# A change to a kernel

A Trainium2 kernel in raw Bass. Each change is traced through the code before it is run; then its result is given, and at the end why.

## The inputs

From the reference program:

~~~python
kernel_name = 'mk_gnn_resnorm_d2_gnn_r32_5546b2'
~~~

The reference program's inputs, by name, type and shape:

~~~text
x: float32 [3125, 128]
src: int32 [53125]
dst: int32 [53125]
edge_type_8: int32 [53125]
L0_gnn_W_w: float32 [8, 128, 128]
L0_gnn_W_al: float32 [8, 128, 128]
L0_gnn_W_ar: float32 [8, 128, 128]
L0_gnn_W_res: float32 [128, 128]
L0_gnn_b_res: float32 [128]
L1_gnn_W1: float32 [128, 128]
L1_gnn_b1: float32 [128]
L1_gnn_g1: float32 [128]
L1_gnn_be1: float32 [128]
L1_gnn_W2: float32 [128, 128]
L1_gnn_b2: float32 [128]
L1_gnn_g2: float32 [128]
L1_gnn_be2: float32 [128]
L1_gnn_W3: float32 [128, 128]
L1_gnn_b3: float32 [128]
~~~

## The kernel

This version passes the check below. Parts that the changes do not touch are left out, as marked.

~~~python
import concourse.bass as bass
from concourse import mybir
from contextlib import ExitStack, contextmanager
import numpy as np
F32 = mybir.dt.float32
F16 = mybir.dt.float16
I32 = mybir.dt.int32
ALU = mybir.AluOpType
ACT = mybir.ActivationFunctionType
AX = mybir.AxisListType
P = 128
N = 3125
F = 128
E = 53125
T = 8
EPS = 1e-5
NB = (N + P - 1) // P
LAST = N - (NB - 1) * P
NPAD = NB * P
SLOTS = T + 1
KT = (E + P - 1) // P
KG = KT + NB + 1
EB = 4
ER = KT // EB
EW = EB * P
ETAIL = E - (ER - 1) * EW
CH = 448
NCH = 7
DW = NCH * CH
NOWHERE = 4095
RING = 4
ROUNDS = (NB - 1) // RING
TB = E // N
MARGIN = 5
GW = 16
GB = P // GW
NG = DW // GW
GH = NG // 2
GR = 32
GROWS = 12
GE = GR * GROWS
GT = GE // P
KW = NB * GW
CROWS = (KT * P + GE) // GR
NTHR = 9
BATCH = [(0, 5), (5, 9), (9, 13), (13, 17)]
OHS = 6
AHS = 4
JR = 6
JP = 3
S1 = 17
def constants():
# ... lines 53 to 62 left out
    for b in range(EB):
        k = EB * p + b
        j, i = k // TB, k % TB
        low = i < MARGIN
# ... lines 67 to 76 left out
class Chain:
    def __init__(self, eng, sem):
        self.eng, self.sem, self.n, self.at = eng, sem, 0, 0
    def step(self, ins):
        self.n += 1
        ins.then_inc(self.sem, 1)
        self.eng.wait_ge(self.sem, self.at + self.n)
    @contextmanager
    def rounds(self, first, last, per):
        n0 = self.n
        with self.eng.Fori(first, last) as i:
            self.at = (i - first) * per if first else i * per
            yield i
        assert self.n - n0 == per, (self.n - n0, per)
        self.n = n0 + (last - first) * per
        self.at = 0
def build(nc, x, src, dst, etype, W_w, W_res, b_res, W1, b1, g1, be1, W2, b2, g2, be2, W3, b3, const, out):
    ctx = ExitStack()
    with ctx:
        def sb(name, shape, dt):
            return ctx.enter_context(nc.sbuf_tensor(name, shape, dt))
        def sem(name):
            return ctx.enter_context(nc.semaphore(name))
        table = nc.dram_tensor("node_table", (NPAD, SLOTS * F), F32, kind="Internal").ap()
        table_rows = table.rearrange("n (t f) -> (n t) f", f=F)
        y_dram = nc.dram_tensor("y_rows", (NPAD, F), F32, kind="Internal").ap()
        x1_dram = nc.dram_tensor("x1_rows", (NPAD, F), F32, kind="Internal").ap()
        packed = nc.dram_tensor("packed_edges", (CROWS, GR), I32, kind="Internal").ap()
        ident = sb("ident", [P, P], F32)
        ident16 = sb("ident16", [P, P], F16)
        ones = sb("ones", [P, P], F32)
        eps = sb("eps", [P, 1], F32)
        iota16 = sb("iota16", [P, KW], F16)
        Wc = sb("Wc", [P, 3, F], F32)
        cols = sb("cols", [P, 7], F32)
        scl = sb("scl", [P, 16], F32)
        row_col = sb("row_col", [P, TB * NB], I32)
        rel_col = sb("rel_col", [P, KT], F32)
        lo_col = sb("lo_col", [P, GT, NG], F16)
        key_col = sb("key_col", [P, GT, NG], F16)
        disC = sb("disC", [P, NB], F32)
        dcc = sb("dcc", [P, NB], F32)
        small = sb("small", [P, 24], F32)
        vall = sb("vall", [P, 8], F32)
        flag = sb("flag", [P, 1], I32)
        valid = sb("valid", [P, 1], F32)
        bst = sb("bst", [P, 8, 6], F32)
        mv = sb("mv", [P, 4, 2], F32)
        sd = sb("sd", [P, 8], F32)
        gs = sb("gs", [P, 2], F32)
        mx = sb("mx", [P, 8], F32)
        Yhl = sb("Yhl", [P, NB, 2 * P], F16)
        U = sb("U", [P, 8 * F], F32)
        def u(a, n=1):
            return U[:, a * F:(a + n) * F]
        w1t, w2t, w3t, w4t, xs1, rs1, ob1, hb1 = (u(a) for a in range(8))
        ring6 = U[:, 0:JR * F].rearrange("p (a f) -> p a f", f=F)
        R = sb("R", [P, 6400], F32)
        S = R[:, 0:NPAD]
        disB = R[:, NPAD:2 * NPAD]
        land = R[:, 0:TB * F].rearrange("p (t f) -> p t f", f=F)
        at = TB * F
        ghl = R[:, at:at + TB * 130].bitcast(F16).rearrange("p (t w) -> p t w", w=260)
        at += TB * 130
        oh = R[:, at:at + OHS * P].bitcast(F16).rearrange("p (t w) -> p t w", w=2 * P)
        at += OHS * P
        aoh = R[:, at:at + AHS * (P + KW) // 2].bitcast(F16).rearrange("p (t w) -> p t w", w=P + KW)
        assert at + AHS * (P + KW) // 2 <= 6400
        A = sb("A", [P, NB, DW], F16)
        Aflat = A[:, :, :].rearrange("p s d -> p (s d)")
# ... lines 147 to 184 left out
        acc = ctx.enter_context(nc.psum_tensor("acc", [P, NCH, 512], F32))
        pst = ctx.enter_context(nc.psum_tensor("pst", [P, 4, P], F32))
        s_const = sem("s_const")
# ... lines 188 to 192 left out
        s_idx = sem("s_idx")
# ... lines 194 to 201 left out
        s_gc = sem("s_gc")
        s_viol = sem("s_viol")
        s_vsum = sem("s_vsum")
        s_flag = sem("s_flag")
# ... lines 206 to 213 left out
        s_tw = [sem(f"s_tw{b}") for b in range(RING)]
        s_vq = sem("s_vq")
        s_pass = sem("s_pass")
        block = ctx.enter_context(nc.Block())
        def blk(c):
            return bass.ds(c * P, P)
# ... lines 220 to 224 left out
        def rounds_of(b):
            return ROUNDS + (b == 0)
        def chunk(c):
            return bass.ds(c * CH, CH)
# ... lines 229 to 261 left out
        def agg_pool(pool, q):
            name, k = stages[q]
            rows = table_rows if name == "l0" else y_dram
            with pool.Fori(0, k // 2) as i:
                for b in range(2):
# ... lines 267 to 269 left out
                    pool.indirect_dma_start(out=gath[:, b, :], out_offset=None, in_=rows[:, :],
                                            in_offset=bass.IndirectOffsetOnAxis(ap=islot[:, b:b + 1], axis=0)
# ... lines 272 to 287 left out
        def agg_pe(pe, q):
# ... lines 289 to 296 left out
            with pe.Fori(0, k // 2) as i:
                for b in range(2):
# ... lines 299 to 301 left out
                    lhs = ones[:] if name == "deg" else gath[:, b, :]
# ... lines 303 to 308 left out
        def general_sp(sp):
            for b in range(RING):
                sp.sem_inc(g_st[b], 16)
            def residual(first, l0):
                def body(c, i, b):
                    sp.wait_ge(g_used, first + c + 1)
                    rows = LAST if isinstance(c, int) else P
                    if l0:
                        sp.dma_start(xs[0:rows, b, :], x[bass.ds(c * P, rows), :]).then_inc(g_res[b], 16)
                        sp.dma_start(rs[:, b, :], table[blk(c), T * F:SLOTS * F]).then_inc(g_res[b], 16)
                    else:
                        sp.dma_start(xs[:, b, :], x1_dram[blk(c), :]).then_inc(g_res[b], 16)
                return body
            def result(stage, dram):
                def body(c, i, b):
                    sp.wait_ge(g_blk, NB * stage + c + 1)
                    rows = LAST if dram is out and isinstance(c, int) else P
                    sp.dma_start(dram[bass.ds(c * P, rows), :], ob[0:rows, b, :]).then_inc(g_st[b], 16)
                return body
            agg_done(sp, 0)
            for first, stage, l0, dram in ((0, 0, True, x1_dram), (NB, 5, False, out)):
                load, put = residual(first, l0), result(stage, dram)
# ... lines 331 to 354 left out
        def general_act(act):
# ... lines 356 to 359 left out
            def copy_block(stage, func, bias=None, scale=None):
                def body(c, i, b):
                    act.wait_ge(g_tr, NB * stage + c + 1)
                    act.sem_inc(s_pass, 1)
                    kw = {} if bias is None else dict(bias=bias, scale=scale)
                    nc.scalar.activation(hb[:, b, :], gS[:, blk(c)], func, **kw).then_inc(g_hb, 1)
# ... lines 366 to 377 left out
            first = copy_block(1, ACT.Copy)
# ... lines 379 to 391 left out
            for j in range(4):
                if j == 0:
                    body = copy_block(2 + j, ACT.Copy)
                elif j < 3:
                    act.wait_ge(g_bn, j)
                    body = copy_block(2 + j, ACT.Relu, gs[:, 1:2], gs[:, 0:1])
                else:
                    body = copy_block(2 + j, ACT.Relu, cols[:, 6:7], 1.0)
                act.wait_ge(g_tr, RING + NB * (2 + j))
                over_blocks(act, body)
                if j < 2:
                    for c in range(NCH):
                        act.wait_ge(g_drain, NCH * (2 + j) + c + 1)
                        nc.scalar.activation(gS[:, chunk(c)], gS[:, chunk(c)], ACT.Identity,
                                             bias=cols[:, 3 * j:3 * j + 1], scale=1.0).then_inc(g_bias, 1)
# ... lines 407 to 411 left out
            first = copy_block(6, ACT.Identity, cols[:, 6:7], 1.0)
# ... lines 413 to 418 left out
        def general_dve(dve):
# ... lines 420 to 437 left out
            def write_out(c, b, stored, nblk):
                dve.wait_ge(g_st[b], stored)
                nc.vector.tensor_scalar(ob[:, b, :], w3t, mv[:, 0, 0:1], sd[:, 1:2], ALU.subtract,
                                        ALU.mult).then_inc(g_blk, 1)
                dve.wait_ge(g_blk, nblk + c + 1)
            def l0_block(c, i, b):
# ... lines 444 to 446 left out
                nc.vector.tensor_scalar(w1t, w4t, 0.0, None, ALU.min).then_inc(g_exp, 1)
                vq.step(nc.vector.scalar_tensor_tensor(w3t, w4t, 0.0, xs[:, b, :], ALU.max, ALU.add))
                dve.sem_inc(g_used, 1)
# ... lines 450 to 458 left out
            for j in range(4):
                def y_block(c, i, b):
                    dve.wait_ge(g_tr, RING + NB * (2 + j) + c + 1)
                    dve.wait_ge(g_st[b], 16 * ((j + 1) * rounds_of(b) + i) + 16)
                    nc.vector.tensor_scalar(ob[:, b, :], pst[:, b % 2, :], disC[:, bass.ds(c, 1)], None,
                                            ALU.mult).then_inc(g_blk, 1)
# ... lines 465 to 467 left out
                for c in range(NCH):
                    nc.vector.tensor_tensor(gS[:, chunk(c)], acc[:, c, 0:CH], gB[:, chunk(c)],
                                            ALU.mult).then_inc(g_drain, 1)
                if j < 2:
                    for c in range(NCH):
                        dve.wait_ge(g_bias, NCH * j + c + 1)
# ... lines 474 to 476 left out
                    nc.vector.bn_aggr(mv[:, 0, :], bst[:, 0:NCH, :].rearrange("p c s -> p (c s)")).then_inc(g_var, 1)
                    dve.wait_ge(g_var, nvar + 2)
                    nvar += 2
                    batch_norm(vq, j).then_inc(g_bn, 1)
            def fin_block(c, i, b):
                dve.wait_ge(g_tr, RING + NB * 6 + c + 1)
                dve.wait_ge(g_res[b], 32 * rounds_of(b) + 16 * i + 16)
                vq.step(nc.vector.tensor_tensor(w3t, pst[:, b % 2, :], xs[:, b, :], ALU.add))
                dve.sem_inc(g_used, 1)
# ... lines 486 to 491 left out
        def general_pe(pe):
            pe.wait_ge(g_const, 1)
            agg_pe(pe, 0)
            pe.sem_inc(g_tr, RING)
            def dis_block(c, i, b):
                pe.wait_ge(g_hb, c + 1)
                pe.wait_ge(g_blk2, c + 1)
                nc.tensor.transpose(pst[:, b % 2, :], hb[:, b, :], ident[:]).then_inc(g_tr, 1)
# ... lines 500 to 502 left out
            def l0_block(c, i, b):
                pe.wait_ge(g_hb, NB + c + 1)
                nc.tensor.transpose(pst[:, b % 2, :], hb[:, b, :], ident[:]).then_inc(g_tr, 1)
                pe.wait_ge(g_blk, c + 1)
                nc.tensor.transpose(pst[:, 2 + b % 2, :], ob[:, b, :], ident[:]).then_inc(g_tr2, 1)
            over_blocks(pe, l0_block)
            pe.wait_ge(g_back, NB)
            for j in range(4):
                def y_block(c, i, b):
                    pe.wait_ge(g_hb, NB * (2 + j) + c + 1)
                    pe.wait_ge(g_blk, NB * (j + 1) + c)
                    nc.tensor.matmul(pst[:, b % 2, :], hb[:, b, :], Wc[:, min(j, 2), :], start=True,
                                     stop=True).then_inc(g_tr, 1)
                over_blocks(pe, y_block)
                agg_pe(pe, 2 + j)
            def fin_block(c, i, b):
                pe.wait_ge(g_hb, NB * 6 + c + 1)
                pe.wait_ge(g_blk, NB * 5 + c)
                nc.tensor.transpose(pst[:, b % 2, :], hb[:, b, :], ident[:]).then_inc(g_tr, 1)
            over_blocks(pe, fin_block)
        def batch_norm(vq, j):
            vq.step(nc.vector.reciprocal(sd[:, 1:2], sd[:, 0:1]))
            vq.step(nc.vector.tensor_tensor(gs[:, 0:1], sd[:, 1:2], cols[:, 3 * j + 1:3 * j + 2], ALU.mult))
            vq.step(nc.vector.tensor_tensor(sd[:, 1:2], mv[:, 0, 0:1], gs[:, 0:1], ALU.mult))
            return nc.vector.tensor_tensor(gs[:, 1:2], cols[:, 3 * j + 2:3 * j + 3], sd[:, 1:2], ALU.subtract)
        def nc_scale(vq, rows, at, n):
            b = small[:, 12:12 + n]
            vq.step(nc.vector.reduce_max(b, rows, axis=AX.X))
            vq.step(nc.vector.tensor_scalar(b, b, 1e-30, None, ALU.max))
# ... lines 532 to 547 stand in the diff
                sp.sem_inc(s_tw[b], 16)
            def load_x(c, count, b):
                rows = LAST if isinstance(c, int) and c == NB - 1 else P
                sp.dma_start(xs[0:rows, b, :], x[bass.ds(c * P, rows), :]).then_inc(s_xin[b], 16)
            for b in range(RING):
                load_x(b, 0, b)
            sp.wait_ge(s_const, 1)
            full = (ER - 1) * EW
            for j, v in enumerate((src, dst, etype)):
                sp.dma_start(e_int[0:ER - 1, j, :], v[0:full].rearrange("(p e) -> p e", e=EW)).then_inc(s_e, 16)
                sp.dma_start(e_int[ER - 1:ER, j, 0:ETAIL], v[full:E].rearrange("(a e) -> a e", a=1)).then_inc(s_e, 16)
            sp.dma_start(n_next[0:ER - 2, :], dst[EW:full].rearrange("(p e) -> p e", e=EW)[:, 0:2]).then_inc(s_e, 16)
            sp.dma_start(n_next[ER - 2:ER - 1, :], dst[full:full + 2].rearrange("(p e) -> p e", e=2)).then_inc(s_e, 16)
            sp.wait_ge(s_pack, 1)
            rows = KT * P // GR
            sp.dma_start(packed[0:rows, :].rearrange("(p r) e -> p (r e)", r=EW // GR), e_pack[0:ER, :]).then_inc(s_packed, 16)
            sp.dma_start(packed[rows:CROWS, :], g_t[0:CROWS - rows, 0:GR]).then_inc(s_packed, 16)
            def store(c, i, b):
                sp.wait_ge(s_ev_a, c + 3)
                sp.dma_start(table[blk(c), :], trow[:, b, :]).then_inc(s_tw[b], 16)
            with sp.Fori(0, ROUNDS - 1) as i:
                for b in range(RING):
                    store(i * RING + b, i, b)
                    sp.wait_ge(s_xfree, i * RING + b + 1)
                    load_x((i + 1) * RING + b, i + 1, b)
            for b in range(RING):
                store((ROUNDS - 1) * RING + b, ROUNDS - 1, b)
                if b == 0:
# ... lines 576 to 584 left out
        def _(pool):
# ... lines 586 to 588 left out
            nc.gpsimd.memset(e_int[:, 2, :], 0).then_inc(s_const, 1)
            nc.gpsimd.memset(ident[:], 0.0).then_inc(s_const, 1)
            pool.wait_ge(s_const, 2)
            nc.gpsimd.affine_select(out=ident[:], in_=ident[:], compare_op=ALU.not_equal, fill=1.0, base=0,
                                    pattern=[[-1, P]], channel_multiplier=1).then_inc(s_const, 1)
# ... lines 594 to 604 left out
            nc.gpsimd.iota(iota16[:], pattern=[[1, KW]], base=0, channel_multiplier=0,
                           allow_small_or_imprecise_dtypes=True).then_inc(s_const, 1)
            pool.wait_ge(s_gidx, 1)
            pool.wait_ge(s_packed, 32)
            for h in range(2):
                for m in range(GROWS):
                    at = h * GE + m * GR
                    pool.indirect_dma_start(out=g_e[0:GH, at:at + GR], out_offset=None, in_=packed[:, :],
                                            in_offset=bass.IndirectOffsetOnAxis(ap=g_idx[0:GH, h, m:m + 1], axis=0)
                                            ).then_inc(s_gf, 16)
            for b in range(RING):
                pool.wait_ge(s_tw[b], 16 * rounds_of(b) + 16)
# ... lines 617 to 622 left out
        def _(act):
            act.sem_inc(s_ev_a, 2)
            act.dma_start(Ww.rearrange("k (t f) -> k t f", t=T), W_w.rearrange("t k f -> k t f")).then_inc(s_w, 16)
# ... lines 626 to 628 left out
            for j, w in enumerate((W1, W2, W3)):
                act.dma_start(Wc[:, j, :], w).then_inc(s_w, 16)
            for j, v in enumerate((b1, g1, be1, b2, g2, be2, b3)):
                act.dma_start(cols[:, j:j + 1], v.rearrange("(f a) -> f a", a=1)).then_inc(s_w, 16)
            act.wait_ge(s_const, 4)
            act.dma_start(x_all[:, 0:NB - 1, :], x[0:(NB - 1) * P, :].rearrange("(c p) f -> p c f", p=P)).then_inc(s_xall, 16)
            act.dma_start(x_all[0:LAST, NB - 1, :], x[(NB - 1) * P:N, :]).then_inc(s_xall, 16)
            def turned(c, b):
                act.wait_ge(s_xt, c + 1)
                nc.scalar.copy(hb[:, b, :], pst[:, b, :]).then_inc(s_xTs, 1)
                act.sem_inc(s_xfree, 1)
            def rows_out(c, i, b):
                act.wait_ge(s_mm1, c + 1)
                act.wait_ge(s_tw[b], 16 * i + 16)
# ... lines 643 to 663 left out
        def stt(*a, **k):
            return nc.vector.scalar_tensor_tensor(*a, **k)
        def magnitude(o, i):
            return nc.vector.tensor_scalar(o.bitcast(I32), i.bitcast(I32), 0x7FFFFFFF, None, ALU.bitwise_and)
        @block.vector
        def _(dve):
# ... lines 670 to 672 left out
            dve.wait_ge(s_const, 4)
# ... lines 674 to 682 left out
            stt(e_pack[0:ER], d, 4096.0, n, ALU.mult, ALU.add).then_inc(s_pack, 1)
# ... lines 684 to 687 left out
            nc.vector.tensor_tensor(as_tiles(ef[:, 3, :]), as_tiles(ef[:, 1, :]), per_tile(base),
                                    ALU.subtract).then_inc(s_ef, 1)
# ... lines 690 to 700 left out
            v.then_inc(s_idx, 1)
# ... lines 702 to 720 left out
            nc.vector.reduce_sum(small[:, 2:3], vall[:], axis=AX.X).then_inc(s_viol, 1)
# ... lines 722 to 728 left out
            dve.sem_inc(s_bnd, 1)
            dve.wait_ge(s_bnp, 2)
            vq.step(nc.vector.tensor_copy(small[:, 5:6], acc[:, 6, 4:5]))
            nc.vector.tensor_scalar(e_f[:, 0, 0:F], Wmax, small[:, 5:6], None, ALU.mult)
            magnitude(e_f[:, 0, F:4 * F], Wc[:, :, :].rearrange("p j f -> p (j f)"))
            for j in range(2):
                magnitude(small[:, 6 + j:7 + j], cols[:, 3 * j + 1:3 * j + 2])
                v = magnitude(small[:, 8 + j:9 + j], cols[:, 3 * j + 2:3 * j + 3])
            vq.step(v)
            vq.step(stt(small[:, 10:12], small[:, 6:8], 1.01 * N ** 0.5, small[:, 8:10], ALU.mult, ALU.add))
            nc.vector.tensor_scalar(e_f[:, 0, F:2 * F], e_f[:, 0, F:2 * F], 1.01 * F ** 0.5, None, ALU.mult)
            for j in range(2):
                w = e_f[:, 0, (2 + j) * F:(3 + j) * F]
                v = nc.vector.tensor_scalar(w, w, small[:, 10 + j:11 + j], None, ALU.mult)
            v.then_inc(s_bnd, 1)
            dve.wait_ge(s_bnp, 3)
            nc_scale(vq, acc[:, 6, :].rearrange("p (q f) -> p q f", f=F), 0, 4)
            dve.wait_ge(s_gf, 16 * 2 * GROWS)
            e, t, a, b, cc = g_e[0:GH], g_t[0:GH], g_a[0:GH], g_b[0:GH], g_c[0:GH]
            vq.step(nc.vector.tensor_scalar(t, e, 12, None, ALU.logical_shift_right))
            for h in range(2):
                v = nc.vector.tensor_scalar(a[:, h * GE:(h + 1) * GE], t[:, h * GE:(h + 1) * GE],
                                            cst[0:GH, 1 + h:2 + h], None, ALU.subtract)
            vq.step(v)
            vq.step(nc.vector.tensor_scalar(b, a, float(GW), None, ALU.is_ge))
            nc.vector.tensor_scalar(cc, a, 0.0, float(GW - 1), ALU.max, ALU.min)
            vq.step(nc.vector.tensor_scalar(t, e, 4095, 7, ALU.bitwise_and, ALU.logical_shift_right))
            vq.step(stt(b, a, 0.0, b, ALU.is_lt, ALU.add))
            vq.step(stt(cc, b, 1024.0, cc, ALU.mult, ALU.add))
            vq.step(stt(a, t, float(GW), cc, ALU.mult, ALU.add))
# ... lines 759 to 765 stand in the diff
            with dve.Else():
                general_dve(dve)
        @block.tensor
        def _(pe):
            pe.wait_ge(s_const, 4)
            pe.wait_ge(s_ef, 1)
            for j in range(4):
                for b in range(EB):
                    m = nc.tensor.transpose(acc[:, j, b * ER:(b + 1) * ER], e_f[0:ER, j, b * P:(b + 1) * P],
                                            ident[0:ER, 0:ER])
            m.then_inc(s_et, 1)
            pe.wait_ge(s_w, 16 * 14)
            def turn(c, count, b):
                pe.wait_ge(s_xin[b], 16 * count + 16)
                if not isinstance(c, int) or c:
                    pe.wait_ge(s_xTs, c)
                nc.tensor.transpose(pst[:, b, :], xs[:, b, :], ident[:]).then_inc(s_xt, 1)
            def products(c, i, b):
                pe.wait_ge(s_xTs, c + 1)
                pe.wait_ge(s_ev_a, c + 1)
                k = 3 * (b % 2)
                for h in range(2):
                    nc.tensor.matmul(acc[:, k + h, 0:512], hb[:, b, :], Ww[:, h * 512:(h + 1) * 512], start=True,
                                     stop=True)
                nc.tensor.matmul(acc[:, k + 2, 0:F], hb[:, b, :], Wres, start=True, stop=False)
                nc.tensor.matmul(acc[:, k + 2, 0:F], ones[0:1, :], bres[0:1, :], start=False,
                                 stop=True).then_inc(s_mm1, 1)
# ... lines 793 to 797 left out
            pe.wait_ge(s_idx, 1)
# ... lines 799 to 813 left out
            nc.tensor.transpose(acc[0:1, 6, 8:8 + P], small[:, 3:4], ident[:]).then_inc(s_bnp, 1)
            pe.wait_ge(s_bnd, 2)
            nc.tensor.matmul(acc[:, 6, 4:5], ones[0:1, :], small[0:1, 4:5], start=True, stop=True).then_inc(s_bnp, 1)
            pe.wait_ge(s_bnd, 3)
            nc.tensor.matmul(acc[:, 6, 0:512], ones[:], e_f[:, 0, :], start=True, stop=True).then_inc(s_bnp, 1)
# ... lines 819 to 827 left out
            nc.tensor.matmul(acc[:, 6, 4:5], ones[:], small[:, 2:3], start=True, stop=True).then_inc(s_vsum, 1)
            pe.wait_ge(s_gc, 1)
# ... lines 830 to 855 left out
~~~

## The check

Each version is built for the chip and then run in the instruction-level simulator with its race detector on. The run must end, and the outputs must be finite and agree with the reference within bounds. A version can fail by a data race, a semaphore race, a deadlock, NaN or inf, wrong values, a read of memory that it has not written, or a refusal by the build. The simulator fills memory that was never written with NaN and refuses most reads of bytes that still belong to an earlier tile. The race detector takes semaphore waits and drains, with what follows from them, as order. Queue order serves between TensorE's matmuls and transposes, except in the row-tile case below; on another engine it does not order a compute instruction's write after an earlier compute instruction's read, whatever the distance. It also counts as data races, when nothing orders them, two engines on one PSUM bank and 32-partition quadrant, reads included; two matmuls from different row tiles of one tiling mode into one bank and quadrant; and two Pool instructions in which different Q7 cores both read or both write the same 16 partitions, the cores being counted from each operand's start partition. A wait on an engine's compute instruction covers its earlier compute instructions. Most reads of SBUF or PSUM bytes last written under another tensor's name are refused, padding included.

## Change 1, to the kernel above

~~~diff
--- before.py
+++ after.py
@@ -532,16 +532,483 @@
             vq.step(nc.vector.tensor_scalar(b.bitcast(I32), b.bitcast(I32), 0x7F800000, None, ALU.bitwise_and))
             vq.step(nc.vector.tensor_scalar(scl[:, 8 + at:8 + at + n], b, 2.0 ** -14, None, ALU.mult))
             vq.step(nc.vector.reciprocal(scl[:, at:at + n], scl[:, 8 + at:8 + at + n]))
+        k_start = sem("k_start")
+        k_ix = sem("k_ix")
+        k_ld = [sem(f"k_ld{q}") for q in range(4)]
+        k_hi = sem("k_hi")
+        k_lo = sem("k_lo")
+        k_oh = sem("k_oh")
+        k_pt = sem("k_pt")
+        k_ao = sem("k_ao")
+        k_pa = sem("k_pa")
+        k_pg = sem("k_pg")
+        k_av = sem("k_av")
+        k_acc = sem("k_acc")
+        k_ldm = sem("k_ldm")
+        k_used = sem("k_used")
+        k_z = sem("k_z")
+        k_ex = sem("k_ex")
+        k_var = sem("k_var")
+        k_sq = sem("k_sq")
+        k_ob = sem("k_ob")
+        k_x1s = sem("k_x1s")
+        k_tx = sem("k_tx")
+        k_hbx = sem("k_hbx")
+        k_y = sem("k_y")
+        k_yh = sem("k_yh")
+        k_yl = sem("k_yl")
+        k_js = sem("k_js")
+        k_jd = sem("k_jd")
+        k_jh = sem("k_jh")
+        k_jf = sem("k_jf")
+        k_dcc = sem("k_dcc")
+        k_ch = sem("k_ch")
+        k_se = sem("k_se")
+        k_sb = sem("k_sb")
+        k_bv = sem("k_bv")
+        k_bs = sem("k_bs")
+        k_bn = sem("k_bn")
+        k_mx = sem("k_mx")
+        k_p1 = sem("k_p1")
+        k_x1l = sem("k_x1l")
+        k_fa = sem("k_fa")
+        k_ft = sem("k_ft")
+        k_fv = sem("k_fv")
+        k_fs = sem("k_fs")
+        k_fo = sem("k_fo")
+        k_out = [sem(f"k_out{b}") for b in range(2)]
+        islot_q = sb("islot_q", [P, TB], I32)
+        HALF = MARGIN
+        L0B = 7 - 1
+        NGR = (NB + 3) // 4
+        x1a = Yhl[:, 0:S1, :].rearrange("p c f -> p (c f)").bitcast(F32).rearrange("p (c f) -> p c f", f=F)
+        x1b = Aflat[:, 0:(NB - S1) * 2 * F].bitcast(F32).rearrange("p (c f) -> p c f", f=F)
+        wabs = sb("wabs", [P, F], F32)
+        wf = Aflat[:, DW:DW + 4 * 512].bitcast(F32).rearrange("p (a w) -> p a w", a=2)
+        of = Aflat[:, 2 * DW:2 * DW + 4 * 512].bitcast(F32).rearrange("p (a w) -> p a w", a=2)
+        mvf = sb("mvf", [P, 2, 4, 2], F32)
+        sdf = sb("sdf", [P, 2, 4], F32)
+        def batches(last):
+            return BATCH[:2] if last else BATCH
+        def tiles_of(last, q):
+            a, e = batches(last)[q]
+            return a, min(e, KT - TB * (NB - 1)) if last else e
+        def over_rounds(eng, body, vq=None, per=0):
+            body(0, True, False)
+            if vq is None:
+                with eng.Fori(1, NB - 1) as j:
+                    body(j, False, False)
+            else:
+                with vq.rounds(1, NB - 1, per) as j:
+                    body(j, False, False)
+            body(NB - 1, False, True)
+        def bank_of(j):
+            return j % 2
+        def bank(b):
+            return b if isinstance(b, int) else bass.ds(b, 1)
+        def quick_pool(pool):
+            pool.wait_ge(s_idx, 1)
+            def gathers(j, first, last):
+                for q in range(len(batches(last))):
+                    pool.wait_ge(k_ix, 4 * j + q + 1)
+                    pool.sem_inc(s_pass, 1)
+                    a, e = tiles_of(last, q)
+                    for i in range(a, e):
+                        pool.indirect_dma_start(out=land[:, i, :], out_offset=None, in_=table_rows[:, :],
+                                                in_offset=bass.IndirectOffsetOnAxis(ap=islot_q[:, i:i + 1], axis=0)
+                                                ).then_inc(k_ld[q], 16)
+            over_rounds(pool, gathers)
         def quick_sp(sp):
-            sp.wait_ge(s_const, 1)
-        def quick_pool(sp):
-            sp.wait_ge(s_const, 1)
-        def quick_act(sp):
-            sp.wait_ge(s_const, 1)
-        def quick_dve(sp, vq):
-            sp.wait_ge(s_const, 1)
-        def quick_pe(sp):
-            sp.wait_ge(s_const, 1)
+            sp.sem_inc(k_x1s, 16)
+            for b in range(RING):
+                sp.wait_ge(s_tw[b], 16 * rounds_of(b) + 16)
+            def load(m):
+                sp.wait_ge(k_used, m + 1)
+                rows = LAST if isinstance(m, int) and m == NB - 1 else P
+                sp.dma_start(xs1[0:rows], x[bass.ds(m * P, rows), :]).then_inc(k_ldm, 16)
+                sp.dma_start(rs1, table[blk(m), T * F:SLOTS * F]).then_inc(k_ldm, 16)
+            def store(m):
+                sp.wait_ge(k_ob, m + 1)
+                sp.dma_start(x1_dram[blk(m), :], ob1).then_inc(k_x1s, 16)
+            load(0)
+            with sp.Fori(0, NB - 2) as m:
+                load(m + 1)
+                store(m)
+            load(NB - 1)
+            store(NB - 2)
+            store(NB - 1)
+            sp.wait_ge(k_p1, 1)
+            sp.wait_ge(k_x1s, 16 * NB + 16)
+            sp.dma_start(x1a, x1_dram[0:S1 * P, :].rearrange("(c p) f -> p c f", p=P)).then_inc(k_x1l, 16)
+            sp.dma_start(x1b, x1_dram[S1 * P:NPAD, :].rearrange("(c p) f -> p c f", p=P)).then_inc(k_x1l, 16)
+            for g in range(NGR):
+                sp.wait_ge(k_fo, g + 1)
+                if g < NGR - 1:
+                    sp.dma_start(out[g * 512:(g + 1) * 512, :].rearrange("(c p) f -> p c f", p=P),
+                                 of[:, g % 2, :].rearrange("p (c f) -> p c f", f=F)).then_inc(k_out[g % 2], 16)
+                else:
+                    sp.dma_start(out[g * 512:N, :], of[0:LAST, g % 2, 0:F]).then_inc(k_out[g % 2], 16)
+            for b in range(2):
+                sp.wait_ge(k_out[b], 16 * ((NGR + 1 - b) // 2))
+        def quick_act(act):
+            for b in range(RING):
+                act.wait_ge(s_tw[b], 16 * rounds_of(b) + 16)
+            act.wait_ge(k_start, 1)
+            def finish_exp(m):
+                act.wait_ge(k_z, m + 1)
+                nc.scalar.activation(w2t, w1t, ACT.Exp).then_inc(k_ex, 1)
+            def finish_roots(m):
+                act.wait_ge(k_var, m + 1)
+                nc.scalar.activation(sd[:, 0:1], mv[:, 0, 1:2], ACT.Sqrt, bias=eps[:], scale=1.0)
+                nc.scalar.activation(sd[:, 1:2], small[:, 20:21], ACT.Sqrt).then_inc(k_sq, 1)
+            def finish_y(m):
+                act.wait_ge(k_tx, m + 1)
+                nc.scalar.copy(hb1, acc[:, 4, 0:F]).then_inc(k_hbx, 1)
+                act.wait_ge(k_y, m + 1)
+                act.sem_inc(s_pass, 1)
+                nc.scalar.activation(Yhl[:, bass.ds(m, 1), 0:F], acc[:, 5:6, 0:F], ACT.Copy,
+                                     scale=dcc[:, bass.ds(m, 1)]).then_inc(k_yh, 1)
+            def work(j, first, last):
+                n = len(batches(last))
+                for q in range(n):
+                    for gi in (2 * q, 2 * q + 1):
+                        act.wait_ge(k_pg, GB * j + gi + 1)
+                        act.sem_inc(s_pass, 1)
+                        nc.scalar.activation(A[:, :, bass.ds(j * P + GW * gi, GW)],
+                                             acc[:, 2 + gi % 2, 0:KW].rearrange("p (s r) -> p s r", r=GW),
+                                             ACT.Copy).then_inc(k_av, 1)
+                    a, e = tiles_of(last, q)
+                    full = BATCH[q][1] - BATCH[q][0]
+                    act.wait_ge(k_ld[q], 16 * (full * j + e - a))
+                    if not first:
+                        act.wait_ge(k_pt, TB * (j - 1) + BATCH[q][1])
+                    nc.scalar.activation(ghl[:, a:e, 0:F], land[:, a:e, :], ACT.Copy,
+                                         scale=scl[:, 0:1]).then_inc(k_hi, 1)
+                    if not first and q == 1:
+                        finish_exp(j - 1)
+                    if not first and q == min(2, n - 1):
+                        finish_roots(j - 1)
+                if not first:
+                    finish_y(j - 1)
+            over_rounds(act, work)
+            finish_exp(NB - 1)
+            finish_roots(NB - 1)
+            finish_y(NB - 1)
+            act.sem_inc(k_jf, 1)
+            for q in range(4):
+                def apply(n, slot):
+                    act.wait_ge(k_jd, NB * q + n + 1)
+                    act.sem_inc(s_pass, 1)
+                    bias, scale = (gs[:, 1:2], gs[:, 0:1]) if q < 3 else (cols[:, 6:7], 1.0)
+                    nc.scalar.activation(ring6[:, slot, :], S[:, blk(n)], ACT.Relu, bias=bias,
+                                         scale=scale).then_inc(k_js, 1)
+                def high(n):
+                    act.wait_ge(k_jd, JR + NB * q + n + 1)
+                    act.sem_inc(s_pass, 1)
+                    if q == 0:
+                        nc.scalar.activation(disB[:, blk(n)], pst[:, 0, :], ACT.Copy).then_inc(k_jf, 1)
+                    else:
+                        nc.scalar.activation(Yhl[:, bass.ds(n, 1), 0:F], pst[:, 0:1, :], ACT.Copy,
+                                             scale=dcc[:, bass.ds(n, 1)]).then_inc(k_jh, 1)
+                if q == 0:
+                    high(0)
+                    with act.Fori(1, NB) as n:
+                        high(n)
+                else:
+                    if q < 3:
+                        act.wait_ge(k_bn, q)
+                    else:
+                        act.wait_ge(k_se, NCH * q)
+                    apply(0, 0)
+                    with act.Fori(0, (NB - 1) // JR) as i:
+                        for m in range(JR):
+                            apply(i * JR + m + 1, (m + 1) % JR)
+                            if m == 0:
+                                act.wait_ge(k_dcc, q)
+                            high(i * JR + m)
+                    high(NB - 1)
+                if q < 2:
+                    for c in range(NCH):
+                        act.wait_ge(k_se, NCH * q + c + 1)
+                        nc.scalar.activation(S[:, chunk(c)], S[:, chunk(c)], ACT.Identity,
+                                             bias=cols[:, 3 * q:3 * q + 1], scale=1.0).then_inc(k_sb, 1)
+                    act.wait_ge(k_bv, q + 1)
+                    nc.scalar.activation(sd[:, 0:1], mv[:, 0, 1:2], ACT.Sqrt, bias=eps[:], scale=1.0).then_inc(k_bs, 1)
+            def roots(g):
+                w = min(4, NB - 4 * g)
+                act.wait_ge(k_fv, g + 1)
+                nc.scalar.activation(sdf[:, g % 2, 0:w], mvf[:, g % 2, 0:w, 1], ACT.Sqrt, bias=eps[:],
+                                     scale=1.0).then_inc(k_fs, 1)
+            act.wait_ge(k_jd, JR + NB * 4)
+            for g in range(NGR):
+                w = min(512, NPAD - 512 * g)
+                act.wait_ge(k_se, NCH * 3 + min(NCH, (512 * g + w + CH - 1) // CH))
+                if g >= 2:
+                    act.wait_ge(k_ft, g - 1)
+                nc.scalar.activation(U[:, (g % 2) * 512:(g % 2) * 512 + w], S[:, 512 * g:512 * g + w], ACT.Identity,
+                                     bias=cols[:, 6:7], scale=1.0).then_inc(k_fa, 1)
+                if g:
+                    roots(g - 1)
+            roots(NGR - 1)
+        def quick_dve(dve, vq):
+            dve.sem_inc(k_used, 1)
+            for a, e in BATCH:
+                nc.vector.tensor_copy(islot_q[:, a:e], row_col[:, a:e]).then_inc(k_ix, 1)
+            nc.vector.tensor_copy(ident16[:], ident[:])
+            nc.vector.memset(ghl[:, :, F:F + 1], 1.0).then_inc(k_start, 1)
+            dve.wait_ge(s_gc, 1)
+            def finish_z(m, bk):
+                dve.wait_ge(k_acc, m + 1)
+                dve.wait_ge(k_ldm, 32 * m + 32)
+                vq.step(stt(w4t, acc[:, bank(bk), 0:F], scl[:, 8:9], rs1, ALU.mult, ALU.add))
+                nc.vector.tensor_scalar(small[:, 20:21], acc[:, bank(bk), F:F + 1], 1.0, None, ALU.add)
+                nc.vector.tensor_scalar(w1t, w4t, 0.0, None, ALU.min).then_inc(k_z, 1)
+                vq.step(stt(w3t, w4t, 0.0, xs1, ALU.max, ALU.add))
+                dve.sem_inc(k_used, 1)
+            def finish_stats(m):
+                dve.wait_ge(k_ex, m + 1)
+                vq.step(stt(w3t, w2t, -1.0, w3t, ALU.add, ALU.add))
+                vq.step(nc.vector.bn_stats(bst[:, 0, :], w3t))
+                dve.sem_inc(s_pass, 1)
+                nc.vector.bn_aggr(mv[:, 0, :], bst[:, 0, :]).then_inc(k_var, 1)
+            def finish_x1(m):
+                dve.wait_ge(k_sq, m + 1)
+                vq.step(nc.vector.reciprocal(sd[:, 2:4], sd[:, 0:2]))
+                if isinstance(m, int) and m == NB - 1:
+                    vq.step(nc.vector.tensor_tensor(sd[:, 3:4], sd[:, 3:4], valid[:], ALU.mult))
+                nc.vector.tensor_scalar(disC[:, bass.ds(m, 1)], sd[:, 3:4], 1.0, None, ALU.mult)
+                nc.vector.tensor_scalar(dcc[:, bass.ds(m, 1)], sd[:, 3:4], scl[:, 1:2], None, ALU.mult)
+                dve.wait_ge(k_x1s, 16 * m + 16)
+                nc.vector.tensor_scalar(ob1, w3t, mv[:, 0, 0:1], sd[:, 2:3], ALU.subtract, ALU.mult).then_inc(k_ob, 1)
+            def finish_low(m):
+                dve.wait_ge(k_yh, m + 1)
+                stt(Yhl[:, bass.ds(m, 1), F:2 * F].rearrange("p a f -> p (a f)"), acc[:, 5, 0:F],
+                    dcc[:, bass.ds(m, 1)], Yhl[:, bass.ds(m, 1), 0:F].rearrange("p a f -> p (a f)"), ALU.mult,
+                    ALU.subtract).then_inc(k_yl, 1)
+            def work(j, first, last):
+                n = len(batches(last))
+                for q in range(n):
+                    for t in range(6 * q, 6 * q + 6):
+                        if not (first and t < AHS):
+                            dve.wait_ge(k_pa, GB * GT * j + t - AHS + 1)
+                        g = GB * j + t // GT
+                        nc.vector.tensor_scalar(aoh[:, t % AHS, 0:P], iota16[:, 0:P],
+                                                lo_col[:, t % GT, bass.ds(g, 1)], None, ALU.is_equal)
+                        nc.vector.tensor_scalar(aoh[:, t % AHS, P:P + KW], iota16[:],
+                                                key_col[:, t % GT, bass.ds(g, 1)], None,
+                                                ALU.is_equal).then_inc(k_ao, 1)
+                    a, e = tiles_of(last, q)
+                    dve.wait_ge(k_hi, 4 * j + q + 1)
+                    stt(ghl[:, a:e, 130:130 + F], land[:, a:e, :], scl[:, 0:1], ghl[:, a:e, 0:F], ALU.mult,
+                        ALU.subtract).then_inc(k_lo, 1)
+                    if not last:
+                        nc.vector.tensor_copy(islot_q[:, a:e],
+                                              row_col[:, bass.ds(TB * j + TB + a, e - a)]).then_inc(k_ix, 1)
+                    for i in range(a, e):
+                        if i >= OHS:
+                            dve.wait_ge(k_pt, TB * j + i - OHS + 1)
+                        elif not first:
+                            before = max(t for t in range(TB) if t % OHS == i)
+                            dve.wait_ge(k_pt, TB * (j - 1) + before + 1)
+                        w = P if HALF <= i < TB - HALF else 2 * P
+                        nc.vector.tensor_scalar(oh[:, i % OHS, 0:w], iota16[:, 0:w],
+                                                rel_col[:, bass.ds(TB * j + i, 1)], None,
+                                                ALU.is_equal).then_inc(k_oh, 1)
+                    if not first and q == 1:
+                        finish_z(j - 1, bank_of(j + 1))
+                    if not first and q == min(2, n - 1):
+                        finish_stats(j - 1)
+                if not first:
+                    finish_x1(j - 1)
+                    finish_low(j - 1)
+            over_rounds(dve, work, vq, 5)
+            finish_z(NB - 1, bank_of(NB - 1))
+            finish_stats(NB - 1)
+            finish_x1(NB - 1)
+            finish_low(NB - 1)
+            vq.step(nc.vector.memset(S[:, DW:], 0.0))
+            for q in range(4):
+                if q == 0:
+                    def diagonal(n, slot):
+                        dve.wait_ge(k_jd, n + 1)
+                        nc.vector.tensor_scalar(ring6[:, slot, :], ident[:], disC[:, bass.ds(n, 1)], None,
+                                                ALU.mult).then_inc(k_js, 1)
+                    diagonal(0, 0)
+                    with dve.Fori(0, (NB - 1) // JR) as i:
+                        for m in range(JR):
+                            diagonal(i * JR + m + 1, (m + 1) % JR)
+                else:
+                    if q == 3:
+                        vq.step(nc.vector.reduce_max(small[:, 16:17], mx[:, 0:NCH], axis=AX.X))
+                        vq.step(nc.vector.tensor_scalar(small[:, 16:17], small[:, 16:17], cols[:, 6:7], 0.0, ALU.add,
+                                                        ALU.max))
+                        vq.step(magnitude(wabs[:], Wc[:, 2, :]))
+                        nc.vector.tensor_scalar(wabs[:], wabs[:], small[:, 16:17], 1.01, ALU.mult,
+                                                ALU.mult).then_inc(k_mx, 1)
+                        dve.wait_ge(k_mx, 2)
+                        nc_scale(vq, pst[:, 3:4, :], 4, 1)
+                    nc.vector.tensor_scalar(dcc[:], disC[:], scl[:, q + 1:q + 2], None, ALU.mult).then_inc(k_dcc, 1)
+                    def low(n):
+                        dve.wait_ge(k_jh, NB * (q - 1) + n + 1)
+                        stt(Yhl[:, bass.ds(n, 1), F:2 * F].rearrange("p a f -> p (a f)"), pst[:, 0, :],
+                            dcc[:, bass.ds(n, 1)], Yhl[:, bass.ds(n, 1), 0:F].rearrange("p a f -> p (a f)"),
+                            ALU.mult, ALU.subtract).then_inc(k_jf, 1)
+                    with dve.Fori(0, NB) as n:
+                        low(n)
+                def stats(c):
+                    w = min(N, (c + 1) * CH) - c * CH
+                    if q < 2:
+                        dve.wait_ge(k_sb, NCH * q + c + 1)
+                        return nc.vector.bn_stats(bst[:, c, :], S[:, c * CH:c * CH + w])
+                    dve.wait_ge(k_se, NCH * q + c + 1)
+                    return nc.vector.reduce_max(mx[:, c:c + 1], S[:, c * CH:c * CH + w], axis=AX.X)
+                if q == 0:
+                    dve.wait_ge(k_jf, NB + 1)
+                for c in range(NCH):
+                    dve.wait_ge(k_ch, NCH * q + c + 1)
+                    stt(S[:, chunk(c)], acc[:, c, 0:CH], scl[:, 9 + q:10 + q], disB[:, chunk(c)], ALU.mult,
+                        ALU.mult).then_inc(k_se, 1)
+                    if c and q < 3:
+                        stats(c - 1)
+                if q < 3:
+                    vq.step(stats(NCH - 1))
+                if q < 2:
+                    nc.vector.bn_aggr(mv[:, 0, :], bst[:, 0:NCH, :].rearrange("p c s -> p (c s)")).then_inc(k_bv, 1)
+                    dve.wait_ge(k_bs, q + 1)
+                    batch_norm(vq, q).then_inc(k_bn, 1)
+            def outputs(g):
+                w = min(4, NB - 4 * g)
+                dve.wait_ge(k_fs, g + 1)
+                vq.step(nc.vector.reciprocal(sdf[:, g % 2, 0:w], sdf[:, g % 2, 0:w]))
+                if g >= 2:
+                    dve.wait_ge(k_out[g % 2], 16 * (g // 2))
+                for k in range(w):
+                    v = nc.vector.tensor_scalar(of[:, g % 2, k * F:(k + 1) * F], wf[:, g % 2, k * F:(k + 1) * F],
+                                                mvf[:, g % 2, k, 0:1], sdf[:, g % 2, k:k + 1], ALU.subtract, ALU.mult)
+                v.then_inc(k_fo, 1)
+            dve.wait_ge(k_x1l, 32)
+            for g in range(NGR):
+                w = min(4, NB - 4 * g)
+                dve.wait_ge(k_ft, g + 1)
+                ps = pst if g % 2 else acc[:, 0, :].rearrange("p (c f) -> p c f", f=F)
+                for c0, c1, x1v, off in ((4 * g, min(4 * g + w, S1), x1a, 0), (max(4 * g, S1), 4 * g + w, x1b, S1)):
+                    if c0 < c1:
+                        lo, hi = c0 - 4 * g, c1 - 4 * g
+                        v = nc.vector.tensor_tensor(wf[:, g % 2, lo * F:hi * F].rearrange("p (c f) -> p c f", f=F),
+                                                    ps[:, lo:hi, :], x1v[:, c0 - off:c1 - off, :], ALU.add)
+                vq.step(v)
+                for k in range(w):
+                    v = nc.vector.bn_stats(bst[:, 4 * (g % 2) + k, :], wf[:, g % 2, k * F:(k + 1) * F])
+                vq.step(v)
+                for k in range(w):
+                    v = nc.vector.bn_aggr(mvf[:, g % 2, k, :], bst[:, 4 * (g % 2) + k, :])
+                v.then_inc(k_fv, 1)
+                if g:
+                    outputs(g - 1)
+            outputs(NGR - 1)
+        def quick_pe(pe):
+            pe.wait_ge(k_start, 1)
+            def finish(m):
+                pe.wait_ge(k_ob, m + 1)
+                nc.tensor.transpose(acc[:, 4, 0:F], ob1, ident[:]).then_inc(k_tx, 1)
+                pe.wait_ge(k_hbx, m + 1)
+                nc.tensor.matmul(acc[:, 5, 0:F], hb1, Wc[:, 0, :], start=True, stop=True).then_inc(k_y, 1)
+            def work(j, first, last):
+                for q in range(len(batches(last))):
+                    for gi in (2 * q, 2 * q + 1):
+                        if not (first and gi < 2):
+                            pe.wait_ge(k_av, GB * j + gi - 1)
+                        for e in range(GT):
+                            t = GT * gi + e
+                            pe.wait_ge(k_ao, GB * GT * j + t + 1)
+                            nc.tensor.matmul(acc[:, 2 + gi % 2, 0:KW], aoh[:, t % AHS, 0:P],
+                                             aoh[:, t % AHS, P:P + KW], start=(e == 0), stop=False).then_inc(k_pa, 1)
+                        nc.tensor.matmul(acc[:, 2 + gi % 2, bass.ds(j * GW, GW)], ident16[:],
+                                         ident16[:, GW * gi:GW * gi + GW], start=False, stop=True).then_inc(k_pg, 1)
+                    pe.wait_ge(k_lo, 4 * j + q + 1)
+                    a, e = tiles_of(last, q)
+                    for i in range(a, e):
+                        pe.wait_ge(k_oh, TB * j + i + 1)
+                        if i < HALF:
+                            halves = [(j - 1, bank_of(j + 1))] * (not first) + [(j, bank_of(j))]
+                        elif i < TB - HALF:
+                            halves = [(j, bank_of(j))]
+                        else:
+                            halves = [(j, bank_of(j)), (j + 1, bank_of(j + 1))]
+                        for n, (b, bk) in enumerate(halves):
+                            own = n if i >= TB - HALF else n + (len(halves) < 2 and i < HALF)
+                            begins = (i == TB - HALF and n == 1) or (first and i == 0)
+                            ends = (i == HALF - 1 and n == 0 and not first) or (last and i == e - 1 and e < BATCH[q][1])
+                            if i == TB - HALF and n == 1 and not first:
+                                pe.wait_ge(k_z, j)
+                            lhs = oh[:, i % OHS, own * P:(own + 1) * P]
+                            nc.tensor.matmul(acc[:, bank(bk), 0:F + 1], lhs, ghl[:, i, 0:F + 1], start=begins,
+                                             stop=False)
+                            v = nc.tensor.matmul(acc[:, bank(bk), 0:F], lhs, ghl[:, i, 130:130 + F], start=False,
+                                                 stop=ends)
+                            if ends:
+                                v.then_inc(k_acc, 1)
+                                if last and i == e - 1:
+                                    pe.sem_inc(k_pt, 1)
+                            if n == len(halves) - 1 and not ends:
+                                v.then_inc(k_pt, 1)
+                if not first:
+                    finish(j - 1)
+            over_rounds(pe, work)
+            finish(NB - 1)
+            pe.wait_ge(k_yl, NB)
+            pe.sem_inc(k_jd, JR)
+            for q in range(4):
+                if q == 3:
+                    pe.wait_ge(k_mx, 1)
+                    nc.tensor.matmul(pst[:, 3, :], ones[:], wabs[:], start=True, stop=True).then_inc(k_mx, 1)
+                if q:
+                    pe.wait_ge(k_se, NCH * q)
+                    pe.wait_ge(k_dcc, q)
+                def job(n, slot):
+                    pe.wait_ge(k_js, NB * q + n + 1)
+                    pe.wait_ge(k_jf, NB * q + n + 1)
+                    lhs, rhs = (ones[:], ring6[:, slot, :]) if q == 0 else (ring6[:, slot, :], Wc[:, min(q, 2), :])
+                    nc.tensor.matmul(pst[:, 0, :], lhs, rhs, start=True, stop=True).then_inc(k_jd, 1)
+                def add(s, half, first=False):
+                    if q and half == 0:
+                        pe.wait_ge(k_jf, NB * q + s + 2)
+                    for c in range(NCH):
+                        lhs = Yhl[:, s, half * F:(half + 1) * F] if first else \
+                            Yhl[:, bass.ds(s, 1), half * F:(half + 1) * F].rearrange("p a f -> p (a f)")
+                        rhs = A[:, s, c * CH:(c + 1) * CH] if first else \
+                            A[:, bass.ds(s, 1), c * CH:(c + 1) * CH].rearrange("p a f -> p (a f)")
+                        nc.tensor.matmul(acc[:, c, 0:CH], lhs, rhs, start=(first and half == 0), stop=False)
+                job(0, 0)
+                add(0, 0, True)
+                add(0, 1, True)
+                with pe.Fori(0, 4) as i:
+                    for h in range(8):
+                        if h % 4 < 3:
+                            m = h - h // 4
+                            job(i * JR + m + 1, (m + 1) % JR)
+                        add(i * 4 + 1 + h // 2, h % 2)
+                if q == 3:
+                    pe.nop().then_inc(k_p1, 1)
+                if q:
+                    pe.wait_ge(k_jf, NB * q + NB + 1)
+                with pe.Fori(0, NCH) as c:
+                    for s in range(S1, NB):
+                        for half in range(2):
+                            v = nc.tensor.matmul(acc[:, bass.ds(c, 1), 0:CH], Yhl[:, s, half * F:(half + 1) * F],
+                                                 A[:, s, bass.ds(c * CH, CH)], start=False,
+                                                 stop=(s == NB - 1 and half == 1))
+                    v.then_inc(k_ch, 1)
+            for g in range(NGR):
+                w = min(4, NB - 4 * g)
+                pe.wait_ge(k_fa, g + 1)
+                if g >= 2:
+                    pe.wait_ge(k_fv, g - 1)
+                ps = pst if g % 2 else acc[:, 0, :].rearrange("p (c f) -> p c f", f=F)
+                for k in range(w):
+                    v = nc.tensor.transpose(ps[:, k, :], U[:, (g % 2) * 512 + k * F:(g % 2) * 512 + (k + 1) * F],
+                                            ident[:])
+                v.then_inc(k_ft, 1)
         @block.sync
         def _(sp):
             for b in range(RING):
@@ -759,7 +1226,7 @@
             vq.step(nc.vector.tensor_scalar(t, e, P - 1, None, ALU.bitwise_and))
             nc.vector.tensor_copy(b, t).then_inc(s_gk, 1)
             dve.wait_ge(s_vsum, 1)
-            nc.vector.tensor_scalar(flag[:], acc[:, 6, 4:5], 1.0, None, ALU.max).then_inc(s_flag, 1)
+            nc.vector.tensor_scalar(flag[:], acc[:, 6, 4:5], 1.0, None, ALU.min).then_inc(s_flag, 1)
             bad = unsorted(dve)
             with dve.If(bad == 0):
                 quick_dve(dve, vq)
~~~

### Trace

**Step 1. The diff, in order.**
- New semaphores `k_*`, and new SBUF `islot_q`, `wabs`, `mvf`, `sdf`. New views: `x1a` over Yhl slots 0..16, `x1b` over A slot 0, `wf` over A slot 1, `of` over A slot 2.
- `quick_pool`: gathers into `land`, increments `k_ld[q]`.
- `quick_sp`: loads `xs1`/`rs1`, stores `ob1`, reloads x1 after `k_p1`, stores `of`.
- `quick_act`, `quick_dve`, `quick_pe`: 25 rounds on acc banks 0,1 (layer 0), 2,3 (A), 4,5 (y). Four stages follow on acc 0..6 and pst, then 7 output groups (`NGR`).
- `flag` uses `ALU.min` in place of `ALU.max`.

**Step 2. The flag.** With no violations, `max(0,1)` gave 1 and took the general branch. `min(0,1)` gives 0, so `bad == 0` now selects the quick branch. The new code therefore runs if the inputs raise no violation.

**Step 3. Tile counts.** KT = 416 and 17·24 = 408, so the last round has 8 tiles in batches (0,5) and (5,8). `k_ld[1]` needs 16·(4·24+3), which is what the pool issues. For A, the last round builds groups 192..195 and NG = 196. Column end is 3072+48+16 = 3136 = DW. These counts agree.

**Step 4. A's PSUM banks 2,3.** Is a bank rewritten under ACT's read? Group G waits `k_av` ≥ G-1, so groups 0..G-2 have been read. `aoh` tile T waits `k_pa` ≥ T-3, so tile T-4 is finished. Both hold across rounds, since 24 % 4 = 0.

**Step 5. Layer-0 banks 0,1.** `k_acc` rises at i = 4 of each round 1..24, and again at i = 7 of the last, giving 25. `finish_z(24)` wants 25. A new bank begins at i = 12 after `k_z` ≥ j, and `finish_z(j-1)` supplies exactly j. `oh` slot 5 across rounds uses before = 11 and slot 4 uses 16, which are the right last users.

**Step 6. Deadlock in the rounds?** At q = 1 DVE builds oh tiles 5..8 (waits up to `k_pt` 17j+3), then waits for `k_acc`, which needs only i = 4. ACT's `finish_exp` waits for `k_z`, then DVE's `finish_stats` at q = 2 waits for `k_ex`. PE's `finish` waits for `k_ob` only after all its tiles. No cycle appears. The steps per round are 2+2+1 = 5, matching `over_rounds(dve, work, vq, 5)`.

**Step 7. DVE writing again what DVE read, in the rounds.** w3t is read by the `ob1` instruction (`k_ob`). The next w3t write comes after `finish_low`'s wait on `k_yh`, which follows `k_y`, which follows PE's wait on `k_ob`. That chain also covers `sd`, `mv` and `dcc`. `small[:, 20:21]` and `w1t` are covered by ACT's increments. `ob1` additionally waits for `k_x1s` 16m+16, i.e. stores 0..m-1.

**Step 8. Gathers.** `land` is rewritten only after `k_ix`, which follows DVE's low-part read, itself behind `k_hi`. `islot_q` is rewritten after `k_hi`, hence after the gathers' completion. Ordered.

**Step 9. The four stages.** `job(n)` writes `pst[:, 0, :]` after `k_jf` ≥ 25q+n+1, so the previous reading is over. `add(s, 0)` waits for low(s) through 25q+s+2. The Fori jobs run 1..24 and the adds 1..16, as intended. Ring slot 0 across stages (n = 24 then n = 0) is covered by `k_bn` or `k_se`. `pst[:, 3, :]` shares a bank with `pst[:, 0, :]`, but `job` waits for `k_dcc` 3, which follows `nc_scale`. Scales line up: `nc_scale(..., 4, 1)` writes scl 4 and 12, read as `q+1` and `9+q` at q = 3.

**Step 10. `k_p1`.** `pe.nop().then_inc(k_p1, 1)` stands after the matmuls that read Yhl 0..16 and A slot 0. SP then writes `x1a` and `x1b` over those bytes. Does the nop's increment prove the matmuls done? The Trainium skill's PSUM page says that an increment on a trailing nop may fire while the matmul is in flight, as only dispatch is awaited. The last read in question is add(16,1), just before the nop, and SP's other wait, `k_x1s`, is long satisfied. This is an unordered write after read on the chip; how the detector classes `nop` is less certain.

**Step 11. Output groups, PSUM side.** Group 0 uses acc bank 0 after ACT's wait for `k_se` 21+2. Group g ≥ 2 waits for `k_fv` ≥ g-1, so DVE has finished reading the same bank for group g-2. Ordered.

**Step 12. Output groups, `wf`.** Two slots, g % 2. Trip g = 0: DVE writes `wf[:, 0]`, takes stats, increments `k_fv` to 1. Trip g = 1: DVE writes `wf[:, 1]`, raises `k_fv` to 2, then calls `outputs(0)`. That waits for `k_fs` 1, steps the reciprocal, and issues four `tensor_scalar` reads of `wf[:, 0]`, the last with `k_fo`.
Trip g = 2: `dve.wait_ge(k_ft, 3)`, then `tensor_tensor` writes `wf[:, 0]`. Does `k_ft` 3 imply the reads ended? PE's third group waits for `k_fa` 3 and `k_fv` 1. ACT's third activation waits for `k_se`, `k_ft` 1, and stands behind `roots(0)`, which waits for `k_fv` 1. All these predate `outputs(0)`. `k_fo` is awaited by SP only; DVE first waits on `k_out[0]` in `outputs(2)`, at the end of trip 3. No `vq.step` lies between the reads and the write.
So DVE's write follows DVE's own read by queue order alone, which the stated check does not accept on this engine. It holds in every schedule, and recurs at g = 3..6.

**Step 13. Neighbours in that loop.** `mvf[:, g % 2]` is rewritten after `vq.step(v)` on the new tensor_tensor and stats, which covers the earlier reads. `sdf` is rewritten by ACT after `k_fv` g+1, later than those reads on DVE. `of` waits for `k_out`. Only `wf` lacks a closing wait.

**Step 14. Weighing.** The rounds and stages hold in the printed lines; aliases in left-out lines cannot be judged. Two unordered writes after reads remain: the nop-guarded reload, met first but dependent on how a nop is treated, and the `wf` reuse, certain by the rule. Both point to a reported data race, with numbers likely sound otherwise. The forecast is a data race.

Verdict before the run: it fails with a data race (chance of passing: 10 in 100).

### Result

The version failed with a data race.

~~~text
RaceCondition: Single-core race (core 0)
WRITE(Yhl) without proper synchronization with prior op READ(Yhl) which is PE instruction #3717, but this WRITE is only synchronized with PE instructions through #3710. The current op is SDMA packets on HWDGE queue of SP (qSPDynamicHW) engines 0,1,2,3,4,5,6,7,8,9,10,11,12,13,14,15 (#135 on engine 0).
Prior Instruction I-7425 :  PE Matmult out=[dt.float32@acc_set+3072:[[3584, 128], [1, 448]]] in=[dt.float16@A_set:R[PE_tmp_7405][[78400, 128], [1, 448]], dt.float16@Yhl_set:R[PE_tmp_7417][[6400, 128], [1, 128]]] start_tensor_calc=False stop_tensor_calc=False tile_size=(128, 128) tile_position=(0, 0) 
Current Instruction I-242 :  SP DMACopy wait:S[k_x1s]>=416 out=[dt.float32@Yhl_set:[[3200, 128], [128, 17], [1, 128]]] in=[dt.float32@x1_rows_set:[[512, 32], [16384, 17], [1, 512]]] queue=qSPDynamicHW mode=Copy oob_is_err=True cce_op=AluOpType.bypass single_packet=False dst_dge_shape=(262144, 4, 512, 17, 1048576, 32, 0, 1) ant_dge_precooked=False  update:S[k_x1l]+=16
~~~

## Trying a fix

Step 10 found the reported fault: the reload of `x1a` writes Yhl while PE #3717 reads it, and the `k_p1` increment on `pe.nop()` leaves SP synchronized only through #3710. The increment belongs on the matmul. Step 12's `wf` reuse is also real and needs DVE to wait for `k_fo`.

~~~diff
--- before.py
+++ after.py
@@ -638,5 +638,5 @@
             store(NB - 2)
             store(NB - 1)
-            sp.wait_ge(k_p1, 1)
+            sp.wait_ge(k_p1, 4)
             sp.wait_ge(k_x1s, 16 * NB + 16)
             sp.dma_start(x1a, x1_dram[0:S1 * P, :].rearrange("(c p) f -> p c f", p=P)).then_inc(k_x1l, 16)
@@ -887,4 +887,5 @@
                                                 mvf[:, g % 2, k, 0:1], sdf[:, g % 2, k:k + 1], ALU.subtract, ALU.mult)
                 v.then_inc(k_fo, 1)
+                dve.wait_ge(k_fo, g + 1)
             dve.wait_ge(k_x1l, 32)
             for g in range(NGR):
@@ -979,5 +980,6 @@
                         rhs = A[:, s, c * CH:(c + 1) * CH] if first else \
                             A[:, bass.ds(s, 1), c * CH:(c + 1) * CH].rearrange("p a f -> p (a f)")
-                        nc.tensor.matmul(acc[:, c, 0:CH], lhs, rhs, start=(first and half == 0), stop=False)
+                        v = nc.tensor.matmul(acc[:, c, 0:CH], lhs, rhs, start=(first and half == 0), stop=False)
+                    return v
                 job(0, 0)
                 add(0, 0, True)
@@ -988,7 +990,7 @@
                             m = h - h // 4
                             job(i * JR + m + 1, (m + 1) % JR)
-                        add(i * 4 + 1 + h // 2, h % 2)
-                if q == 3:
-                    pe.nop().then_inc(k_p1, 1)
+                        v = add(i * 4 + 1 + h // 2, h % 2)
+                    if q == 3:
+                        v.then_inc(k_p1, 1)
                 if q:
                     pe.wait_ge(k_jf, NB * q + NB + 1)
~~~

The loop runs four times, so `k_p1` reaches 4 only when the last matmul of `add(16, 1)` completes, which covers every earlier read of the reloaded bytes. The new `k_fo` wait counts outputs already issued by DVE, so it adds no cycle, and it closes the `wf` reads before trip g + 2 writes. The remaining risk is a fault in left-out aliases or late stages that the first report hid; a pass is likely. Chance of passing: 84 in 100.

The patched version failed with a data race.

~~~text
RaceCondition: Single-core race (core 0)
WRITE(U) without proper synchronization with prior op READ(U) that updates k_x1s to 416, but this WRITE only waited on k_x1s >= 400. The prior op is SDMA packets on HWDGE queue of SP (qSPDynamicHW) engines 0,1,2,3,4,5,6,7,8,9,10,11,12,13,14,15 (#134 on engine 0).
Prior Instruction I-239 :  SP DMACopy wait:S[k_ob]>=25 out=[dt.float32@x1_rows_set+393216:[[128, 128], [1, 128]]] in=[dt.float32@U_set+768:[[1024, 128], [1, 128]]] queue=qSPDynamicHW mode=Copy oob_is_err=True cce_op=AluOpType.bypass single_packet=False ant_dge_precooked=True  update:S[k_x1s]+=16
Current Instruction I-2046 : ACT Activation wait:S[k_se]>=24 out=[dt.float32@U_set+512:[[1024, 128], [1, 512]]] in=[dt.float32@R_set+512:[[6400, 128], [1, 512]], dt.float32@cols_set+6:[[7, 128], [1, 1]], 1, 0] func=ActivationFunctionType.Identity  update:S[k_fa]++1
~~~

### A second try, on top of the first

The first fault is gone: no Yhl race is reported, and another that it hid now shows. The SP store of block 24 reads `ob1`, `U_set+768`, and raises `k_x1s` to 416. The ACT Identity activation of output group 1 writes U columns 512 to 1023, which contain `ob1`, columns 768 to 895. ACT is ordered only behind `k_x1s` 400, which DVE awaited before writing the last `ob1`. `ring6` ends at column 767, so the stages never needed the store's end. Change 1's output loop reuses U without that wait; SP's own wait for 416 does not reach ACT. ACT has to await 16 * NB + 16 = 416, the initial 16 plus 25 stores. Placing it before the loop, beside the `k_jd` wait, guards every group.

~~~diff
--- before.py
+++ after.py
@@ -741,4 +741,5 @@
                                      scale=1.0).then_inc(k_fs, 1)
             act.wait_ge(k_jd, JR + NB * 4)
+            act.wait_ge(k_x1s, 16 * NB + 16)
             for g in range(NGR):
                 w = min(512, NPAD - 512 * g)
~~~

All 25 stores are issued by SP before its `k_p1` wait, so 416 is reached without anything from the output groups and no cycle arises. The full count proves that the last read of `ob1` ended. The other slots, `hb1`, `xs1` and `rs1`, are closed by `k_y` and `k_ldm` chains. What remains is a later fault in the output groups or wrong values, neither yet shown. Chance of passing: 85 in 100.

The patched version passed the check.

With the last wait added the check passes. Both reported races are cured. The `k_fo` wait, which no run tested alone, is not proven needed by the runs, and the patched version was not run on a chip. It adds some order: DVE waits after each output group, and ACT's group 0, which writes only columns 0 to 511 of U, also waits for the last store.

## Why change 1 failed

The PSUM page of the Trainium skill decides the first race: a nop's increment waits only for dispatch of the earlier instructions, while one attached to a matmul fires on completion. Matmuls complete in program order, so the last matmul of `add(16, 1)` covers every earlier read of Yhl slots 0..16 and A slot 0. Later matmuls in the stages read slots 17..24.

The second race follows the DMA page: only the full count shows that a DMA has ended. SP waited for that count, but nothing that ACT awaited came after SP's wait.

Before the change the quick branch held only stubs and the flag selected the general branch, so none of these accesses existed.

A chip could be harmed: x1 bytes could replace Yhl values that a matmul still reads (not run).

The trace in hindsight. Step 10 decided it: it named the nop, the `x1a` write and `add(16,1)`, and the result settles its doubt about how the checker classes a nop. Step 12's `wf` reuse was not run alone; the patched version closes it with `dve.wait_ge(k_fo, g + 1)` at the end of `outputs`.

One hazard was missed. Step 11 took only the PSUM side of the output groups, while ACT's group 1 writes the part of U that holds `ob1`. The first try's run exposed it, and the patched version closes it with `act.wait_ge(k_x1s, 16 * NB + 16)`. Step 14 rightly set aliases in left-out lines aside, but this alias is printed, so its count of two unordered writes after reads is false: this is a third. Step 13's "Only `wf` lacks a closing wait" holds for the buffers of DVE's loop, not for U in ACT's output loop.

To carry over. When a DMA reuses SBUF that matmuls have read, check that its wait rests on an increment attached to a matmul at or after the last read, or to a drain after it, not on a trailing nop. For scratch reused at a phase change, also check that the engine about to write it is ordered after the last outgoing DMA store from it.
